# A change to a kernel

A Trainium2 kernel in raw Bass. Each change is traced through the code before it is run; then its result is given, and at the end why.

## The inputs

From the reference program:

~~~python
kernel_name = 'mk_seq_postln_d2_jaxref_r8_aa3fa8'
~~~

The reference program's inputs, by name, type and shape:

~~~text
L0_attn_x: float32 [4, 512, 128]
L0_attn_W_dkv: float32 [128, 32]
L0_attn_W_uk: float32 [32, 512]
L0_attn_W_uv: float32 [32, 512]
L0_attn_W_dq: float32 [128, 64]
L0_attn_W_uq: float32 [64, 512]
L0_attn_W_qr: float32 [64, 256]
L0_attn_W_kr: float32 [128, 32]
L0_attn_W_out: float32 [512, 128]
L0_attn_idx_wq: float32 [128, 256]
L0_attn_idx_wk: float32 [128, 64]
L0_attn_idx_w: float32 [4]
L0_attn_raw_delta: float32 [16]
L0_ffn_input_ids: int32 [2, 64]
L0_ffn_gate_w: float32 [16, 128]
L0_ffn_gate_b: float32 [16]
L0_ffn_w13: float32 [16, 128, 128]
L0_ffn_w2: float32 [16, 128, 64]
L0_ffn_w13_s: float32 [128, 128]
L0_ffn_w2_s: float32 [128, 64]
L1_attn_in_proj_w: float32 [512, 128]
L1_attn_conv_w: float32 [256, 1, 4]
L1_attn_conv_b: float32 [256]
L1_attn_x_proj_w: float32 [40, 256]
L1_attn_dt_proj_w: float32 [256, 8]
L1_attn_dt_proj_b: float32 [256]
L1_attn_A_log: float32 [256, 16]
L1_attn_D: float32 [256]
L1_attn_out_proj_w: float32 [128, 256]
L1_ffn_wg: float32 [128, 8]
L1_ffn_W: float32 [8, 128, 128]
L1_ffn_b: float32 [8, 128]
~~~

## The kernel

This version passes the check below. Parts that the changes do not touch are left out, as marked.

~~~python
from contextlib import ExitStack, contextmanager
import numpy as np
import concourse.bass as bass
from concourse import mybir
F32 = mybir.dt.float32
F16 = mybir.dt.float16
BF16 = mybir.dt.bfloat16
U32 = mybir.dt.uint32
ALU = mybir.AluOpType
ACT = mybir.ActivationFunctionType
AX = mybir.AxisListType
B, L, D = 4, 512, 128
P = 128
NT = L // P
NH, DH, DR, DC, DQ = 8, 64, 32, 32, 64
HALF = DR // 2
NIH = 4
TOPK, LW = 96, 64
NREM = TOPK - LW
NCOL = P // 4
SCALE = float(DH + DR) ** -0.5
NEG_TOP = -3.0e38
NEG = -1.0e30
NE, INTER, TOP_E = 16, 64, 4
ROUTE = 2.5
DI, DS, DCONV, DTR = 256, 16, 4, 8
# ... lines 27 to 31 left out
    def __init__(self, sem, per, unit=1, first=0):
        self.sem, self.per, self.unit, self.first, self.k = sem, per, unit, first, 0
    def up(self):
        self.k = self.k % self.per + 1
        return self.unit
    def now(self, b):
        return self.at(b, self.k)
    def at(self, b, k):
        row, ahead = b if isinstance(b, tuple) else (b, 0)
        return row * (self.per * self.unit) + (self.first + k + ahead * self.per) * self.unit
def index_width(i):
    return P * i + P - LW
def first_width(i):
    return TOPK if i == 0 else LW
def build(nc, x, w128, w64, consts, setup_c, out, at128, at64, atc, ats):
    with ExitStack() as ctx:
        def sb(name, shape, dt=F32):
            return ctx.enter_context(nc.sbuf_tensor(name, shape, dt))
        def semaphore(name):
            return ctx.enter_context(nc.semaphore(name))
        def signal(name, per, unit=1, first=0):
            s = Signal(semaphore(name), per, unit, first)
            signals[name] = s
            return s
        signals = {}
        bank = [ctx.enter_context(nc.psum_tensor(f"bank{n}", [P, 512], F32)) for n in range(8)]
# ... lines 58 to 75 left out
        def co(name):
            return piece(CO, atc, name)
        def once(name):
# ... lines 79 to 85 stand in the diff
        WQ = sb("WQ", [64, 2, 256])
        WVO = sb("WVO", [P, 2, D])
        trig = sb("trig", [P, 2, 9, HALF])
# ... lines 89 to 97 left out
        XT = sb("XT", [P, L])
        KI = sb("KI", [P, L])
        KT = sb("KT", [P, L])
# ... lines 101 to 115 stand in the diff
        SRd = sb("SRd", [P, 8, 32])
# ... lines 117 to 120 left out
        QA = sb("QA", [P, NH, 2, 32])
        QB = sb("QB", [P, NH, 2, 32])
        KD = QB[:, :, :, :].rearrange("p (n a) k c -> p n a (k c)", n=NT)
# ... lines 124 to 141 stand in the diff
        nml = sb("nml", [P, NH])
# ... lines 143 to 150 left out
        Y1 = sb("Y1", [P, NT, D])
# ... lines 152 to 164 left out
        SG = sb("SG", [P, 2, L])
# ... lines 166 to 171 left out
        U = sb("U", [P, 2, L])
# ... lines 173 to 185 left out
        mk_bf = sb("mk_bf", [P, NT, NE2], BF16)
# ... lines 187 to 198 stand in the diff
        s_load = semaphore("weights_loaded")
        s_later = semaphore("later_weights_loaded")
        set_v = Signal(semaphore("setup_vector"), SET_VEC)
        s_seta = semaphore("setup_scalar")
        s_setp = semaphore("setup_tensor")
        hold_dve, hold_pe = semaphore("hold_vector"), semaphore("hold_tensor")
        hold_pool, hold_sp = semaphore("hold_gpsimd"), semaphore("hold_sync")
# ... lines 206 to 210 left out
        vec = signal("vector_step", PER["vec"])
        vec2 = signal("vector_step_rest", PER["vec2"])
        vec_k = signal("vector_step_keys", PER["vec_k"])
        act_s = signal("scalar_step", PER["act"])
        act_k = signal("scalar_step_keys", PER["act_k"])
        act2 = signal("scalar_step_rest", PER["act2"])
# ... lines 217 to 221 left out
        kr_sp = signal("kr_logs_ready", 1)
# ... lines 223 to 229 stand in the diff
        q_ps = signal("q_in_psum", NT)
        q_sp = signal("q_logs_ready", NT)
        q_rows = signal("q_rows_ready", NT)
# ... lines 233 to 245 stand in the diff
        pr_ok = signal("picked_probs_ready", NT)
        pbd_ok = signal("picked_probs_spread", NT)
        ro_ps = signal("picked_out_in_psum", NT)
# ... lines 249 to 253 left out
        pl_ok = signal("local_probs_ready", 2 * NT)
        pt_ps = signal("local_probs_t_in_psum", 2 * NT)
        pt_sb = signal("local_probs_t_in_sbuf", 2 * NT)
# ... lines 257 to 353 left out
        @block.sync
# ... lines 355 to 370 stand in the diff
                    sp.wait_ge(ro_sb.sem, ro_sb.at(b, i + 1))
                    to = scr[i % 2].rearrange("(b x a) (h e) -> a b h x e", b=4, a=4, h=NH)
                    for a in range(4):
                        for bb in range(4):
                            p0 = 32 * a + 8 * bb
                            sp.dma_start(to[a, bb], RO[p0:p0 + 8, :, :]).then_inc(ro_st.sem, ro_st.up())
                    sp.wait_ge(ro_st.sem, ro_st.at(b, 16 * (i + 1)))
                    if i >= 1:
                        sp.wait_ge(on_ok.sem, on_ok.at(b, i))
                    sp.dma_start(RB[:, :, :].rearrange("p h e -> p (h e)"), scr[i % 2]).then_inc(rb_in.sem, rb_in.up())
# ... lines 381 to 431 left out
        def _(pe):
            mm = pe.matmul
            def turn(o, i_, k=P):
                return pe.transpose(o, i_, ident[0:k, 0:k])
# ... lines 436 to 447 left out
            def keys(b):
                pe.wait_ge(x_in.sem, x_in.at(b, 1))
                pe.sem_inc(hold_pe, 1)
                for i in range(NT):
                    m = turn(bank[0][:, i * P:(i + 1) * P], X[:, i, :])
                m.then_inc(xt_ps.sem, xt_ps.up())
                yield
# ... lines 455 to 461 stand in the diff
                pe.wait_ge(proj_sb.sem, proj_sb.at(b, 1))
                mm(bank[1][0:64, :], w("dq"), XT[:, :], start=True, stop=True).then_inc(proj_ps.sem, proj_ps.up())
# ... lines 464 to 472 left out
                pe.sem_inc(hold_pe, 1)
# ... lines 474 to 493 stand in the diff
                    yield
                    yield
                    pe.wait_ge(q_rows.sem, q_rows.at(b, i + 1))
                    pe.wait_ge(ix_relu.sem, ix_relu.at(b, 4 * i + 4))
                    pe.sem_inc(hold_pe, 1)
# ... lines 499 to 532 left out
                    def local_out(g):
# ... lines 534 to 538 left out
                        for hh in range(4):
                            h = 4 * g + hh
                            first = table[0:W0, 0, 0:DC] if i == 0 else prev_c[:, i - 1, :]
# ... lines 542 to 554 left out
                    yield
# ... lines 556 to 611 stand in the diff
                    yield
                    pe.wait_ge(pbd_ok.sem, pbd_ok.at(b, i + 1))
                    pe.sem_inc(hold_pe, 1)
# ... lines 615 to 621 stand in the diff
                yield
# ... lines 623 to 636 left out
            def rest(b, alone=False):
# ... lines 638 to 651 left out
                def second(p):
                    free = ht_ok if p < 8 else hu_ok
                    pe.wait_ge(free.sem, free.at(b, p + 1))
                    kk = P if p < 8 else 64
# ... lines 656 to 772 left out
        def _(act):
# ... lines 774 to 780 left out
            def keys(b):
                act.wait_ge(xt_ps.sem, xt_ps.at(b, 1))
                A(XT[:, :], bank[0][:, :], ACT.Copy).then_inc(xt_sb.sem, xt_sb.up())
                yield
                for k, dst in enumerate((KI[:, :], QI[:, 0, :], QI[:, 1, :], CQ[:, :])):
                    act.wait_ge(proj_ps.sem, proj_ps.at(b, k + 1))
                    src = bank[1][0:64, :] if k == 3 else bank[1 + k][:, :]
                    A(dst, src, ACT.Copy).then_inc(proj_sb.sem, proj_sb.up())
                act.wait_ge(kv_ps.sem, kv_ps.at(b, 1))
                kr = bank[0][:, 0:256].rearrange("p (n c) -> p n c", n=NT)[:, :, 32:64]
                softplus_logs(b, act_k, kr, [kr_e[:, s, :, :] for s in range(3)], kr_sp)
# ... lines 792 to 807 stand in the diff
                    softplus_logs(b, act_s, bank[0][:, 0:256], [q_e[:, s, :] for s in range(3)], q_sp)
# ... lines 809 to 814 left out
                    A(QBT[:, :, :].rearrange("p a c -> p (a c)"), bank[2][:, :], ACT.Copy).then_inc(qT_sb.sem, qT_sb.up())
                    if i == 0:
                        act.wait_ge(qT_ps.sem, qT_ps.at(b, 2))
                        A(QAT[:, :, :].rearrange("p a c -> p (a c)"), bank[3][:, :], ACT.Copy).then_inc(qT_sb.sem, qT_sb.up())
# ... lines 819 to 829 left out
                    def local_keys(g):
# ... lines 831 to 836 left out
                        A(PLT2[:, :, :].rearrange("p a c -> p (a c)"), bank[1][:, :], ACT.Copy).then_inc(pt_sb.sem, pt_sb.up())
                    local_probs(0)
                    yield
                    if i >= 1:
                        act.wait_ge(oT_ps.sem, oT_ps.at(b, i))
                        A(OT[:, :, :].rearrange("p a c -> p (a c)"), bank[4][:, 256:512], ACT.Copy).then_inc(oT_sb.sem, oT_sb.up())
                    local_keys(0)
                    local_probs(1)
# ... lines 845 to 867 stand in the diff
                    yield
                    act.wait_ge(ro_ps.sem, ro_ps.at(b, i + 1))
# ... lines 870 to 873 left out
                    A(RO[:, :, 0:DC], bank[1][:, 0:256].rearrange("p (x c) -> p x c", x=8), ACT.Copy).then_inc(ro_sb.sem, ro_sb.up())
# ... lines 875 to 999 left out
        def _(pool):
# ... lines 1001 to 1003 left out
            def tiles(b):
                pool.wait_ge(attn_done.sem, attn_done.at(b, 0))
                pool.wait_ge(x_in.sem, x_in.at(b, 1))
# ... lines 1007 to 1025 stand in the diff
                    yield
            def close(b):
# ... lines 1028 to 1059 left out
        def _(dve):
            TT, TS, STT, CP = dve.tensor_tensor, dve.tensor_scalar, dve.scalar_tensor_tensor, dve.tensor_copy
            def keys(b):
# ... lines 1063 to 1070 left out
                CP(table[:, :, 0:DC], kv[:, :, 0:DC])
                CP(prev_c[:, :, :], bank[0][0:64, 288:384].rearrange("p (n c) -> p n c", n=3))
# ... lines 1073 to 1080 stand in the diff
                               trig[:, s, 0:NT, :], ALU.mult)
                m.then_inc(vec_k.sem, vec_k.up())
                dve.wait_ge(vec_k.sem, vec_k.now(b))
                for k in range(2):
# ... lines 1085 to 1100 stand in the diff
                TT(mj[:, :], ml[:, :], RB[:, :, 32], ALU.max).then_inc(vec.sem, vec.up())
                dve.wait_ge(vec.sem, vec.now(b))
                TT(dm[:, 0, :], ml[:, :], mj[:, :], ALU.subtract)
                TT(dm[:, 1, :], RB[:, :, 32], mj[:, :], ALU.subtract).then_inc(dm_ok.sem, dm_ok.up())
                dve.wait_ge(dm_ok.sem, dm_ok.now(b))
            def merge_b(b, i):
# ... lines 1107 to 1109 left out
                TT(den[:, 1, :], RB[:, :, 33], em[:, 1, :], ALU.mult).then_inc(vec.sem, vec.up())
                dve.wait_ge(vec.sem, vec.now(b))
# ... lines 1112 to 1123 left out
            def merge_c(b, i):
                dve.wait_ge(at_ps.sem, at_ps.at(b, i + 1))
                dve.wait_ge(x_copied.sem, x_copied.at(b, 1))
                TT(Y1[:, i, :], bank[4][:, 0:P], Y1[:, i, :], ALU.add).then_inc(at_used.sem, at_used.up())
            def tiles(b):
                def rotate(dst, src, n, cos, sin, tc, tsn, done):
                    for s, tmp in ((cos, tc), (sin, tsn)):
                        m = TT(tmp.rearrange("p n (k c) -> p n k c", k=2), src.rearrange("p n (k c) -> p n k c", k=2),
                               s.unsqueeze(1).unsqueeze(1).to_broadcast([P, n, 2, HALF]), ALU.mult)
                    m.then_inc(vec.sem, vec.up())
                    dve.wait_ge(vec.sem, vec.now(b))
# ... lines 1135 to 1143 stand in the diff
                    for h in range(1, NIH):
                        dve.wait_ge(ix_relu.sem, ix_relu.at(b, 4 * i + h + 1))
                        STT(out=score[:, 0, 0:Wi], in0=relu_s[:, h, 0:Wi], scalar=w("idxw")[:, h:h + 1],
                                 in1=score[:, 0, 0:Wi], op0=ALU.mult, op1=ALU.add).then_inc(ix_used.sem, ix_used.up())
                        dve.wait_ge(ix_used.sem, ix_used.now(b))
                    lo = 0 if i == 0 else Wi - P
# ... lines 1150 to 1155 stand in the diff
                             in1=q_e[:, 2, :], op0=ALU.max, op1=ALU.add).then_inc(vec.sem, vec.up())
                    dve.wait_ge(vec.sem, vec.now(b))
                    CP(QA[:, :, 0, :], bank[0][:, 256:512].rearrange("p (h c) -> p h c", h=NH))
                    CP(QB[:, :, 0, :], bank[0][:, 256:512].rearrange("p (h c) -> p h c", h=NH))
# ... lines 1160 to 1176 stand in the diff
                            m = dve.tensor_reduce(ml[:, 4 * g + k:4 * g + k + 3:2],
                                                  bank[2 + k][:, :].rearrange("p (h c) -> p h c", h=2)[:, :, c0:224],
                                                  AX.X, ALU.max)
                        m.then_inc(vec.sem, vec.up())
                        dve.wait_ge(vec.sem, vec.now(b))
# ... lines 1182 to 1242 stand in the diff
                    if i == 0:
                        TT(SR[:, :, :], sp_, co("rmask"), ALU.add).then_inc(vec.sem, vec.up())
                        dve.wait_ge(vec.sem, vec.now(b))
# ... lines 1246 to 1248 left out
                    dve.tensor_reduce(RO[:, :, 32], sp_, AX.X, ALU.max).then_inc(vec.sem, vec.up())
                    dve.wait_ge(vec.sem, vec.now(b))
                    TT(SRd[:, :, :], sp_, RO[:, :, 32:33].to_broadcast([P, 8, 32]), ALU.subtract).then_inc(sr_d.sem, sr_d.up())
# ... lines 1252 to 1292 left out
            def rest(b, alone=False):
# ... lines 1294 to 1360 left out
                for j in range(2):
# ... lines 1362 to 1365 left out
                    for k in range(1, DCONV):
                        done = cv_ok if k == DCONV - 1 else vec2
# ... lines 1368 to 1516 left out
            dve.memset(ones_bf[:, :], 1.0)
# ... lines 1518 to 1524 stand in the diff
            CP(WQ[:, 0, :], wh("qr"))
            dve.wait_ge(s_seta, 2)
            TS(Aneg[:, :, :], Aneg[:, :, :], -1.0, None, ALU.mult).then_inc(set_v.sem, set_v.up())
            dve.wait_ge(set_v.sem, set_v.k)
            TS(dl[:, 1, :], dl[:, 0, :], 1.0, None, ALU.add).then_inc(set_v.sem, set_v.up())
            dve.wait_ge(set_v.sem, set_v.k)
            dve.reciprocal(dl[:, 2, :], dl[:, 1, :]).then_inc(set_v.sem, set_v.up())
            dve.wait_ge(set_v.sem, set_v.k)
            TS(dl[:, 3, :], dl[:, 2, :], -2.0 * np.pi, np.pi, ALU.mult, ALU.add).then_inc(set_v.sem, set_v.up())
            dve.wait_ge(set_v.sem, set_v.k)
# ... lines 1535 to 1544 left out
            TS(dl[:, 7, :], dl[:, 4, :], -1.0, None, ALU.mult).then_inc(set_v.sem, set_v.up())
            dve.wait_ge(set_v.sem, set_v.k)
# ... lines 1547 to 1551 left out
            TT(trig[:, 1, :, :], once("sinb"), cd, ALU.mult)
            TT(trig_t[:, 1, :, :], once("cosb"), sd, ALU.mult).then_inc(set_v.sem, set_v.up())
            dve.wait_ge(set_v.sem, set_v.k)
# ... lines 1555 to 1569 stand in the diff
    where, cols, off = {}, [], 0
    for name, a in pieces.items():
        a = np.asarray(a)
# ... lines 1573 to 1579 left out
def constants():
# ... lines 1581 to 1583 left out
    pos = np.zeros((P, 9), np.float32)
# ... lines 1585 to 1593 left out
    w192 = np.arange(192)[None, :] - 64
    lm[:, 1, 32:224][(w192 <= p) & (w192 >= p - (LW - 1))] = 0
    a, bb, xx, j = (np.arange(P) // 32)[:, None, None], (np.arange(P) // 8 % 4)[:, None, None], \
# ... lines 1597 to 1608 stand in the diff
    from concourse.bass_utils import run_bass_kernel_spmd as _run
    a = {k: np.asarray(v) for k, v in inputs.items()}
# ... lines 1611 to 1629 left out
    w64, at64 = pack({
        "qr": g("W_qr"), "uqT": g("W_uq").reshape(DQ, NH, DH).transpose(2, 1, 0),
        "ukT": g("W_uk").reshape(DC, NH, DH).transpose(2, 1, 0), "uvT": g("W_uv").reshape(DC, NH, DH).transpose(2, 1, 0),
# ... lines 1633 to 1639 stand in the diff
    nc = _bacc.Bacc("TRN2", target_bir_lowering=False, num_devices=1)
    aps = [nc.dram_tensor(k, v.shape, mybir.dt.from_np(v.dtype), kind="ExternalInput").ap() for k, v in arrays.items()]
    o = nc.dram_tensor("out", (B, L, D), F32, kind="ExternalOutput").ap()
# ... lines 1643 to 1646 left out
~~~

## The check

Each version is built for the chip and then run in the instruction-level simulator with its race detector on. The run must end, and the outputs must be finite and agree with the reference within bounds. A version can fail by a data race, a semaphore race, a deadlock, NaN or inf, wrong values, a read of memory that it has not written, or a refusal by the build. The simulator fills memory that was never written with NaN and refuses most reads of bytes that still belong to an earlier tile.

## Change 1, to the kernel above

~~~diff
--- before.py
+++ after.py
@@ -79,7 +79,6 @@
             return piece(CS, ats, name)
         ident = co("ident")
         ident_bf = sb("ident_bf", [P, P], BF16)
-        ident_h = sb("ident_h", [P, P], F16)
         tri_bf = sb("tri_bf", [P, P], BF16)
         ones_bf = sb("ones_bf", [P, P], BF16)
         lmask_bf = sb("lmask_bf", [P, 2, 224], BF16)
@@ -101,15 +100,15 @@
         QI = sb("QI", [P, 2, L])
         CQ = sb("CQ", [64, L])
         table = sb("table", [P, NT, 64])
-        tparts = sb("tparts", [P, NT, 3, 64], BF16)
+        T64 = XT[0:64, :]
+        RR = sb("RR", [64, NREM, 64])
         prev_c = sb("prev_c", [64, 3, DC])
         relu_s = sb("relu_s", [P, NIH, 448])
         score = sb("score", [P, 2, 448])
-        tres = score[:, :, :].rearrange("p a c -> p (a c)")[:, 0:512].rearrange("p (s n c) -> p s n c", s=2, n=NT)
         top = sb("top", [P, NREM])
         idx = sb("idx", [P, NREM], U32)
         idxT = sb("idxT", [P, NCOL], U32)
-        idxh = sb("idxh", [P, NCOL], F16)
+        rowT = sb("rowT", [P, 2, NCOL], U32)
         q_e = sb("q_e", [P, 3, 256])
         kr_e = q_e[:, :, 0:NT * DR].rearrange("p s (n c) -> p s n c", n=NT)
         SR = sb("SR", [P, 8, 32])
@@ -124,18 +123,14 @@
         QBT = sb("QBT", [P, 4, P])
         QT = sb("QT", [P, NH, 2, NCOL])
         QBD = sb("QBD", [P, NCOL, 2, 4, NH])
-        ib = sb("ib", [P, 2, 4 * P], F16)
-        onehot = sb("onehot", [P, 2, NT, 4 * P], BF16)
-        QAT = onehot[:, 1, :, :].rearrange("p n c -> p (n c)").bitcast(F32)[:, 0:4 * P].rearrange("p (a c) -> p a c", a=4)
-        G = sb("G", [P, NCOL, 64])
-        g_c = sb("g_c", [P, 8, DR])
-        g_s = sb("g_s", [P, 2, 8, DR])
-        GR = sb("GR", [P, 8, DR])
-        GT = sb("GT", [P, 2, NCOL, 32])
+        QAT = sb("QAT", [P, 4, P])
+        G = sb("G", [P, 2, NCOL, 64])
+        GT = sb("GT", [P, NCOL, 2, 32])
+        stage = GT[:, :, :, :].rearrange("p (a t) k c -> p a (t k c)", a=4)
         PBD = sb("PBD", [P, 8, 4, 4, NH])
         RO = sb("RO", [P, 8, 34])
         RB = sb("RB", [P, NH, 34])
-        PL = relu_s[:, 0:2, :].rearrange("p a (b c) -> p (a b) c", b=2)
+        PL = sb("PL", [P, 4, 224])
         PLT1 = sb("PLT1", [TOPK, 4, P])
         PLT2 = sb("PLT2", [P, 4, P])
         ml = sb("ml", [P, NH])
@@ -187,12 +182,13 @@
         keep = sb("keep", [P, NT, NE2])
         gate = sb("gate", [P, NT, NE2])
         csum = sb("csum", [P, NE2])
-        SG_turn = (SG, G[:, 0:2 * L // 64, :].rearrange("p (k n) c -> p k (n c)", k=2))
+        SG_turn = (SG, G[:, 0, 0:2 * L // 64, :].rearrange("p (k n) c -> p k (n c)", k=2))
         HT_turn = (HT[:, :], KI[:, :])
         gated = big[:, 0, :, :].rearrange("p j (e d) -> p (j e) d", e=4)
         gsum = big[:, 1, 0, 0:D]
         GTs = CT[0:NE2, :]
         OUT = CV[:, :, :].rearrange("p j t -> p (j t)")[:, 0:NT * D].rearrange("p (n d) -> p n d", n=NT)
+        key_rows = nc.dram_tensor("key_rows", [L * NREM, 64], F32, kind="Internal").ap()
         scr = nc.dram_tensor("rows_bounce", [2, P, NH * 34], F32, kind="Internal").ap()
         comb_rows = nc.dram_tensor("comb_rows", [NE, L], F32, kind="Internal").ap()
         bc_rows = nc.dram_tensor("bc_rows", [2 * DS, L], F32, kind="Internal").ap()
@@ -223,7 +219,12 @@
         kv_in = signal("kv_dup_ready", 1)
         kt_ps = signal("kt_in_psum", 1)
         kt_sb = signal("kt_in_sbuf", 1)
-        parts_ok = signal("table_parts_ready", 1)
+        table_ok = signal("table_ready", 1)
+        tt_ps = signal("table_t_in_psum", 1)
+        tt_sb = signal("table_t_in_sbuf", 1)
+        tr_ps = signal("turned_rows_in_psum", 4 * NT)
+        tr_sb = signal("turned_rows_in_sbuf", 4 * NT)
+        tr_st = signal("turned_rows_stored", NT, 16)
         ix_ps = signal("index_scores_in_psum", 4 * NT)
         ix_relu = signal("index_relu_ready", 4 * NT)
         ix_used = signal("index_relu_used", 4 * NT)
@@ -233,13 +234,7 @@
         qT_ps = signal("qt_in_psum", NT + 1)
         qT_sb = signal("qt_in_sbuf", NT + 1)
         idx_ok = signal("idx_columns_ready", NT)
-        ib_ps = signal("idx_spread_in_psum", 8 * NT)
-        ib_sb = signal("idx_spread_in_sbuf", 8 * NT)
-        oh_ok = signal("onehot_round_ready", 8 * NT)
-        g_round = signal("rows_round_in_psum", 8 * NT)
-        g_sb = signal("rows_in_sbuf", 4 * NT)
-        g_sin = signal("rows_sin_ready", 4 * NT)
-        g_rot = signal("rows_turned", 4 * NT)
+        g_in = [[signal(f"picked_rows_{c}_in_slot_{k}", 4 * NT, 16) for c in range(4)] for k in range(2)]
         gt_ok = signal("picked_keys_ready", NT)
         sr_ps = signal("picked_scores_in_psum", NT)
         sr_d = signal("picked_scores_shifted", NT)
@@ -355,16 +350,26 @@
         def _(sp):
             def load(b):
                 sp.dma_start(X[:, :, :], x[b].rearrange("(n p) d -> p n d", p=P)).then_inc(x_in.sem, x_in.up())
+            def store_turned(b, kt):
+                sp.wait_ge(tr_sb.sem, tr_sb.at(b, 4 * kt + 4))
+                sp.dma_start(key_rows.rearrange("(n p j) c -> n p (j c)", n=NT, p=P)[kt],
+                             GT[:, :, :, :].rearrange("p t k c -> p (t k c)")).then_inc(tr_st.sem, tr_st.up())
             def keys(b):
                 for _ in range(KEY_PHASES):
                     yield
             def tiles(b, last=False):
+                store_turned(b, 0)
                 if not last:
                     sp.wait_ge(x_copied.sem, x_copied.at(b, 1))
                     sp.sem_inc(hold_sp, 1)
                     load(b + 1)
-                for i in range(NT):
-                    for _ in range(TILE_PHASES - 1):
+                yield
+                for i in range(NT):
+                    for _ in range(6):
+                        yield
+                    if i + 1 < NT:
+                        store_turned(b, i + 1)
+                    for _ in range(TILE_PHASES - 7):
                         yield
                     if i == 0:
                         sp.wait_ge(attn_done.sem, attn_done.at(b, 0))
@@ -455,7 +460,6 @@
                 pe.wait_ge(xt_sb.sem, xt_sb.at(b, 1))
                 if isinstance(b, tuple):
                     pe.wait_ge(ro_sb.sem, ro_sb.at(b[0], NT))
-                    pe.wait_ge(g_sb.sem, g_sb.at(b[0], 4 * NT))
                 mm(bank[1][:, :], w("wk2"), XT[:, :], start=True, stop=True).then_inc(proj_ps.sem, proj_ps.up())
                 mm(bank[2][:, :], w("wq")[:, 0:P], XT[:, :], start=True, stop=True).then_inc(proj_ps.sem, proj_ps.up())
                 mm(bank[3][:, :], w("wq")[:, P:2 * P], XT[:, :], start=True, stop=True).then_inc(proj_ps.sem, proj_ps.up())
@@ -474,20 +478,36 @@
                 for i in range(NT):
                     m = turn(bank[1][:, i * P:(i + 1) * P], KD[:, i, :, :].rearrange("p a c -> p (a c)"))
                 m.then_inc(kt_ps.sem, kt_ps.up())
-                yield
+                for i in range(NT):
+                    m = turn(bank[2][0:64, i * P:(i + 1) * P], table[:, i, :])
+                m.then_inc(tt_ps.sem, tt_ps.up())
+                yield
+            def turned_rows(b, kt):
+                pe.wait_ge(tt_sb.sem, tt_sb.at(b, 1))
+                if kt == 0:
+                    pe.wait_ge(kt_sb.sem, kt_sb.at(b, 1))
+                for a in range(4):
+                    if a >= 2:
+                        pe.wait_ge(tr_sb.sem, tr_sb.at(b, 4 * kt + a - 1))
+                    mm(bank[2 + a % 2][:, :], T64[:, kt * P:(kt + 1) * P],
+                       RR[:, 8 * a:8 * a + 8, :].rearrange("p j c -> p (j c)"), start=True, stop=True).then_inc(tr_ps.sem, tr_ps.up())
+            def index_scores(b, i):
+                Wi = index_width(i)
+                for h in range(NIH):
+                    if h >= 2:
+                        pe.wait_ge(tr_sb.sem, tr_sb.at(b, 4 * i + h + 1))
+                    o = 64 * (h % 2)
+                    mm(bank[h][:, 0:Wi], QI[o:o + 64, h // 2, i * P:(i + 1) * P], KI[o:o + 64, 0:Wi],
+                                  start=True, stop=True).then_inc(ix_ps.sem, ix_ps.up())
             def tiles(b):
+                turned_rows(b, 0)
+                index_scores(b, 0)
+                yield
                 for i in range(NT):
                     Wi, W0 = index_width(i), first_width(i)
                     c0 = 96 - W0
-                    if i == 0:
-                        pe.wait_ge(kt_sb.sem, kt_sb.at(b, 1))
-                    else:
+                    if i >= 1:
                         pe.wait_ge(ro_sb.sem, ro_sb.at(b, i))
-                        pe.wait_ge(g_sb.sem, g_sb.at(b, 4 * i))
-                    for h in range(NIH):
-                        o = 64 * (h % 2)
-                        mm(bank[h][:, 0:Wi], QI[o:o + 64, h // 2, i * P:(i + 1) * P], KI[o:o + 64, 0:Wi],
-                                      start=True, stop=True).then_inc(ix_ps.sem, ix_ps.up())
                     pe.wait_ge(ix_relu.sem, ix_relu.at(b, 4 * i + 1))
                     mm(bank[0][:, :], CQ[:, i * P:(i + 1) * P], WQ[:, :, :].rearrange("p a c -> p (a c)"),
                                  start=True, stop=True).then_inc(q_ps.sem, q_ps.up())
@@ -556,56 +576,24 @@
                     local_out(0)
                     local_turn(1)
                     yield
-                    def spread(r):
-                        if r < 2:
-                            pe.wait_ge(pt_sb.sem, pt_sb.at(b, 2 * i + 2))
-                            pe.wait_ge(idx_ok.sem, idx_ok.at(b, i + 1))
-                        else:
-                            pe.wait_ge(ib_sb.sem, ib_sb.at(b, 8 * i + r - 1))
-                        for q in range(4):
-                            t = 4 * r + q
-                            m = mm(bank[r % 2][:, q * P:(q + 1) * P], idxh[:, t:t + 1].to_broadcast([P, P]),
-                                   ident_h[:, :], start=True, stop=True)
-                        m.then_inc(ib_ps.sem, ib_ps.up())
-                    def pick(r):
-                        c = r // 2
-                        pe.wait_ge(oh_ok.sem, oh_ok.at(b, 8 * i + r + 1))
-                        if r % 2 == 0:
-                            if c >= 2:
-                                pe.wait_ge(g_sb.sem, g_sb.at(b, 4 * i + c - 1))
-                            else:
-                                pe.wait_ge(pl_ok.sem, pl_ok.at(b, 2 * i + 2))
-                        for q in range(4):
-                            for kt in range(i + 1):
-                                kk = 64 if kt == i else P
-                                for part in range(3):
-                                    m = mm(bank[2 + c % 2][:, (4 * (r % 2) + q) * 64:(4 * (r % 2) + q + 1) * 64],
-                                           onehot[0:kk, r % 2, kt, q * P:(q + 1) * P],
-                                           tparts[0:kk, kt, part, :], start=(kt == 0 and part == 0),
-                                           stop=(kt == i and part == 2))
-                        m.then_inc(g_round.sem, g_round.up())
-                    spread(0)
                     local_out(1)
-                    spread(1)
-                    yield
-                    if i == 0:
-                        pe.wait_ge(parts_ok.sem, parts_ok.at(b, 1))
-                    for c in range(4):
-                        pick(2 * c)
-                        if c < 3:
-                            spread(2 * c + 2)
-                        pick(2 * c + 1)
-                        if c < 3:
-                            spread(2 * c + 3)
-                        yield
+                    if i + 1 < NT:
+                        turned_rows(b, i + 1)
+                        index_scores(b, i + 1)
+                    yield
+                    yield
+                    yield
+                    yield
+                    yield
                     pe.wait_ge(gt_ok.sem, gt_ok.at(b, i + 1))
-                    pe.wait_ge(ib_sb.sem, ib_sb.at(b, 8 * i + 8))
+                    if i + 1 < NT:
+                        pe.wait_ge(ix_relu.sem, ix_relu.at(b, 4 * i + 8))
                     pe.sem_inc(hold_pe, 1)
                     for t in range(NCOL):
                         xx, a = t // 4, t % 4
                         for kind in range(2):
                             m = mm(bank[0][32 * a:32 * a + 32, 32 * xx:32 * xx + 32],
-                                   QBD[:, t, kind, :, :].rearrange("p b h -> p (b h)"), GT[:, kind, t, :],
+                                   QBD[:, t, kind, :, :].rearrange("p b h -> p (b h)"), GT[:, t, kind, :],
                                    start=(kind == 0), stop=(kind == 1))
                     m.then_inc(sr_ps.sem, sr_ps.up())
                     yield
@@ -615,7 +603,7 @@
                     for t in range(NCOL):
                         xx, a = t // 4, t % 4
                         m = mm(bank[1][32 * a:32 * a + 32, 32 * xx:32 * xx + 32],
-                               PBD[:, xx, a, :, :].rearrange("p b h -> p (b h)"), G[:, t, 0:DC], start=True, stop=True)
+                               PBD[:, xx, a, :, :].rearrange("p b h -> p (b h)"), G[:, i % 2, t, 0:DC], start=True, stop=True)
                     m.then_inc(ro_ps.sem, ro_ps.up())
                     yield
             def merges(b):
@@ -792,16 +780,29 @@
                 yield
                 act.wait_ge(kt_ps.sem, kt_ps.at(b, 1))
                 A(KT[:, :], bank[1][:, :], ACT.Copy).then_inc(kt_sb.sem, kt_sb.up())
-                yield
+                act.wait_ge(tt_ps.sem, tt_ps.at(b, 1))
+                A(T64, bank[2][0:64, :], ACT.Copy).then_inc(tt_sb.sem, tt_sb.up())
+                yield
+            def turned_rows(b, kt):
+                for a in range(4):
+                    act.wait_ge(tr_ps.sem, tr_ps.at(b, 4 * kt + a + 1))
+                    if kt >= 1:
+                        act.wait_ge(tr_st.sem, tr_st.at(b, kt))
+                    A(stage[:, a, :], bank[2 + a % 2][:, :], ACT.Copy).then_inc(tr_sb.sem, tr_sb.up())
+            def index_relu(b, i):
+                Wi = index_width(i)
+                for h in range(NIH):
+                    act.wait_ge(ix_ps.sem, ix_ps.at(b, 4 * i + h + 1))
+                    if i >= 1:
+                        act.wait_ge(ix_used.sem, ix_used.at(b, 4 * i + h - 3))
+                    A(relu_s[:, h, 0:Wi], bank[h][:, 0:Wi], ACT.Relu).then_inc(ix_relu.sem, ix_relu.up())
             def tiles(b):
-                for i in range(NT):
-                    Wi, W0 = index_width(i), first_width(i)
+                turned_rows(b, 0)
+                index_relu(b, 0)
+                yield
+                for i in range(NT):
+                    W0 = first_width(i)
                     c0 = 96 - W0
-                    for h in range(NIH):
-                        act.wait_ge(ix_ps.sem, ix_ps.at(b, 4 * i + h + 1))
-                        if i >= 1:
-                            act.wait_ge(ix_used.sem, ix_used.at(b, 4 * i + h - 3))
-                        A(relu_s[:, h, 0:Wi], bank[h][:, 0:Wi], ACT.Relu).then_inc(ix_relu.sem, ix_relu.up())
                     act.wait_ge(q_ps.sem, q_ps.at(b, i + 1))
                     if i >= 1:
                         act.wait_ge(q_rows.sem, q_rows.at(b, i))
@@ -845,23 +846,14 @@
                     yield
                     local_keys(1)
                     yield
-                    def spread(r):
-                        act.wait_ge(ib_ps.sem, ib_ps.at(b, 8 * i + r + 1))
-                        if r >= 2:
-                            act.wait_ge(oh_ok.sem, oh_ok.at(b, 8 * i + r - 1))
-                        A(ib[:, r % 2, :], bank[r % 2][:, :], ACT.Copy).then_inc(ib_sb.sem, ib_sb.up())
-                    spread(0)
-                    spread(1)
-                    yield
-                    for c in range(4):
-                        if c < 3:
-                            spread(2 * c + 2)
-                            spread(2 * c + 3)
-                        act.wait_ge(g_round.sem, g_round.at(b, 8 * i + 2 * c + 2))
-                        if i >= 1 and c == 0:
-                            act.wait_ge(ro_ps.sem, ro_ps.at(b, i))
-                        A(G[:, 8 * c:8 * c + 8, :].rearrange("p a c -> p (a c)"), bank[2 + c % 2][:, :], ACT.Copy).then_inc(g_sb.sem, g_sb.up())
-                        yield
+                    if i + 1 < NT:
+                        turned_rows(b, i + 1)
+                        index_relu(b, i + 1)
+                    yield
+                    yield
+                    yield
+                    yield
+                    yield
                     yield
                     act.wait_ge(sr_d.sem, sr_d.at(b, i + 1))
                     A(PR[:, :, :], SRd[:, :, :], ACT.Exp, scale=SCALE).then_inc(pr_ok.sem, pr_ok.up())
@@ -1007,19 +999,26 @@
                 pool.wait_ge(xt_ps.sem, xt_ps.at(b, 1))
                 pool.sem_inc(hold_pool, 1)
                 pool.tensor_copy(Y1[:, :, :], X[:, :, :]).then_inc(x_copied.sem, x_copied.up())
-                for i in range(NT):
-                    for _ in range(7):
+                def gather(i, c):
+                    pool.wait_ge(idx_ok.sem, idx_ok.at(b, i + 1))
+                    pool.wait_ge(tr_st.sem, tr_st.at(b, i + 1))
+                    if i >= 2:
+                        pool.wait_ge(ro_ps.sem, ro_ps.at(b, i - 1))
+                    pool.sem_inc(hold_pool, 1)
+                    for t in range(8 * c, 8 * c + 8):
+                        pool.indirect_dma_start(out=G[:, i % 2, t, :], out_offset=None, in_=key_rows[0:(i + 1) * P * NREM, :],
+                                                in_offset=bass.IndirectOffsetOnAxis(ap=rowT[:, i % 2, t:t + 1], axis=0)).then_inc(g_in[i % 2][c].sem, g_in[i % 2][c].up())
+                for c in range(4):
+                    gather(0, c)
+                yield
+                for i in range(NT):
+                    for _ in range(9):
                         yield
                     for c in range(4):
-                        pool.wait_ge(g_sb.sem, g_sb.at(b, 4 * i + c + 1))
-                        if 4 * i + c >= 2:
-                            pool.wait_ge(g_rot.sem, g_rot.at(b, 4 * i + c - 1))
-                        sn = trig[:, 1, 8, :].unsqueeze(1).to_broadcast([P, 8, HALF])
-                        part = G[:, 8 * c:8 * c + 8, :]
-                        pool.tensor_tensor(g_s[:, c % 2, :, 0:HALF], part[:, :, DC:DC + HALF], sn, ALU.mult)
-                        pool.tensor_tensor(g_s[:, c % 2, :, HALF:DR], part[:, :, DC + HALF:64], sn, ALU.mult).then_inc(g_sin.sem, g_sin.up())
+                        if i + 1 < NT:
+                            gather(i + 1, c)
                         yield
-                    for _ in range(TILE_PHASES - 11):
+                    for _ in range(TILE_PHASES - 13):
                         yield
             def merges(b):
                 for _ in range(MERGE_PHASES):
@@ -1073,8 +1072,8 @@
                 for k in range(2):
                     CP(KD[:, :, k, 0:DC], kv[:, :, 0:DC])
                 STT(out=table[:, :, DC:64], in0=kv[:, :, DC:64], scalar=0.0, in1=kr_e[:, 2, :, :],
-                         op0=ALU.max, op1=ALU.add).then_inc(vec_k.sem, vec_k.up())
-                dve.wait_ge(vec_k.sem, vec_k.now(b))
+                         op0=ALU.max, op1=ALU.add).then_inc(table_ok.sem, table_ok.up())
+                dve.wait_ge(table_ok.sem, table_ok.now(b))
                 for s in range(2):
                     for hf in range(2):
                         m = TT(krot[:, s, :, HALF * hf:HALF * hf + HALF], table[:, :, DC + HALF * hf:DC + HALF * hf + HALF],
@@ -1085,16 +1084,6 @@
                     TT(KD[:, :, k, DC:DC + HALF], krot[:, 0, :, 0:HALF], krot[:, 1, :, HALF:DR], ALU.subtract)
                     m = TT(KD[:, :, k, DC + HALF:64], krot[:, 0, :, HALF:DR], krot[:, 1, :, 0:HALF], ALU.add)
                 m.then_inc(kv_in.sem, kv_in.up())
-                CP(tparts[:, :, 0, :], table[:, :, :]).then_inc(vec_k.sem, vec_k.up())
-                dve.wait_ge(vec_k.sem, vec_k.now(b))
-                TT(tres[:, 0, :, :], table[:, :, :], tparts[:, :, 0, :], ALU.subtract).then_inc(vec_k.sem, vec_k.up())
-                dve.wait_ge(vec_k.sem, vec_k.now(b))
-                CP(tparts[:, :, 1, :], tres[:, 0, :, :]).then_inc(vec_k.sem, vec_k.up())
-                dve.wait_ge(vec_k.sem, vec_k.now(b))
-                TT(tres[:, 1, :, :], tres[:, 0, :, :], tparts[:, :, 1, :], ALU.subtract).then_inc(vec_k.sem, vec_k.up())
-                dve.wait_ge(vec_k.sem, vec_k.now(b))
-                CP(tparts[:, :, 2, :], tres[:, 1, :, :]).then_inc(parts_ok.sem, parts_ok.up())
-                dve.wait_ge(parts_ok.sem, parts_ok.now(b))
                 yield
             def merge_a(b, i):
                 dve.wait_ge(rb_in.sem, rb_in.at(b, i + 1))
@@ -1135,9 +1124,8 @@
                     TT(dst[:, :, 0:HALF], tc[:, :, 0:HALF], tsn[:, :, HALF:DR], ALU.subtract)
                     TT(dst[:, :, HALF:DR], tc[:, :, HALF:DR], tsn[:, :, 0:HALF], ALU.add).then_inc(done.sem, done.up())
                     dve.wait_ge(done.sem, done.now(b))
-                for i in range(NT):
-                    Wi, W0 = index_width(i), first_width(i)
-                    c0 = 96 - W0
+                def index_sum(i):
+                    Wi = index_width(i)
                     dve.wait_ge(ix_relu.sem, ix_relu.at(b, 4 * i + 1))
                     TS(score[:, 0, 0:Wi], relu_s[:, 0, 0:Wi], w("idxw")[:, 0:1], None, ALU.mult).then_inc(ix_used.sem, ix_used.up())
                     dve.wait_ge(ix_used.sem, ix_used.now(b))
@@ -1150,6 +1138,31 @@
                     mask = co("top0") if i == 0 else co("top1")
                     TT(score[:, 0, lo:Wi], score[:, 0, lo:Wi], mask, ALU.add).then_inc(vec.sem, vec.up())
                     dve.wait_ge(vec.sem, vec.now(b))
+                def top8(i, r):
+                    Wi = index_width(i)
+                    cur, nxt = score[:, r % 2, 0:Wi], score[:, (r + 1) % 2, 0:Wi]
+                    dve.sem_inc(hold_dve, 1)
+                    dve.max(top[:, 8 * r:8 * r + 8], cur).then_inc(vec.sem, vec.up())
+                    dve.wait_ge(vec.sem, vec.now(b))
+                    dve.sem_inc(hold_dve, 1)
+                    m = dve.max_index(idx[:, 8 * r:8 * r + 8], top[:, 8 * r:8 * r + 8], cur)
+                    if r < 3:
+                        m = dve.match_replace(nxt, top[:, 8 * r:8 * r + 8], cur, NEG_TOP)
+                    m.then_inc(vec.sem, vec.up())
+                    dve.wait_ge(vec.sem, vec.now(b))
+                def row_numbers(i):
+                    dve.transpose(idxT[:, :], idx[:, :]).then_inc(vec.sem, vec.up())
+                    dve.wait_ge(vec.sem, vec.now(b))
+                    TS(rowT[:, i % 2, :], idxT[:, :], float(NREM), co("rank"), ALU.mult, ALU.add).then_inc(idx_ok.sem, idx_ok.up())
+                    dve.wait_ge(idx_ok.sem, idx_ok.now(b))
+                index_sum(0)
+                for r in range(4):
+                    top8(0, r)
+                row_numbers(0)
+                yield
+                for i in range(NT):
+                    W0 = first_width(i)
+                    c0 = 96 - W0
                     yield
                     dve.wait_ge(q_sp.sem, q_sp.at(b, i + 1))
                     STT(out=muq[:, :, :].rearrange("p h c -> p (h c)"), in0=bank[0][:, 0:256], scalar=0.0,
@@ -1160,17 +1173,6 @@
                     rotate(QA[:, :, 1, :], muq[:, :, :], NH, trig[:, 0, i, :], trig[:, 1, i, :], qr_c[:, :, :], qr_s[:, :, :], vec)
                     rotate(QB[:, :, 1, :], muq[:, :, :], NH, trig[:, 0, 4 + i, :], trig[:, 1, 4 + i, :], qr_c[:, :, :], qr_s[:, :, :], q_rows)
                     yield
-                    def top8(r):
-                        cur, nxt = score[:, r % 2, 0:Wi], score[:, (r + 1) % 2, 0:Wi]
-                        dve.sem_inc(hold_dve, 1)
-                        dve.max(top[:, 8 * r:8 * r + 8], cur).then_inc(vec.sem, vec.up())
-                        dve.wait_ge(vec.sem, vec.now(b))
-                        dve.sem_inc(hold_dve, 1)
-                        m = dve.max_index(idx[:, 8 * r:8 * r + 8], top[:, 8 * r:8 * r + 8], cur)
-                        if r < 3:
-                            m = dve.match_replace(nxt, top[:, 8 * r:8 * r + 8], cur, NEG_TOP)
-                        m.then_inc(vec.sem, vec.up())
-                        dve.wait_ge(vec.sem, vec.now(b))
                     def local_max(g):
                         dve.wait_ge(sl_ps.sem, sl_ps.at(b, 2 * i + g + 1))
                         for k in range(2):
@@ -1182,61 +1184,46 @@
                         TS(nml[:, 4 * g:4 * g + 4], ml[:, 4 * g:4 * g + 4], -SCALE, None, ALU.mult).then_inc(ml_ok.sem, ml_ok.up())
                     if i >= 1:
                         merge_a(b, i - 1)
-                    top8(0)
-                    if i >= 1:
                         merge_b(b, i - 1)
                     yield
                     local_max(0)
-                    top8(1)
-                    top8(2)
-                    yield
-                    top8(3)
-                    dve.transpose(idxT[:, :], idx[:, :]).then_inc(vec.sem, vec.up())
+                    yield
+                    local_max(1)
+                    dve.transpose(QT[:, :, :, :], QA[:, :, :, :]).then_inc(vec.sem, vec.up())
                     dve.wait_ge(vec.sem, vec.now(b))
-                    CP(idxh[:, :], idxT[:, :]).then_inc(idx_ok.sem, idx_ok.up())
-                    dve.wait_ge(idx_ok.sem, idx_ok.now(b))
-                    local_max(1)
+                    yield
                     if i >= 1:
                         merge_c(b, i - 1)
-                    yield
-                    yield
-                    dve.transpose(QT[:, :, :, :], QA[:, :, :, :]).then_inc(vec.sem, vec.up())
-                    dve.wait_ge(vec.sem, vec.now(b))
                     for bb in range(4):
                         m = CP(QBD[32 * bb:32 * bb + 32, :, :, bb, :].rearrange("p t k h -> p k h t"),
                                QT[32 * bb:32 * bb + 32, :, :, :].rearrange("p h k t -> p k h t"))
                     yield
-                    def onehots(r):
-                        dve.wait_ge(ib_sb.sem, ib_sb.at(b, 8 * i + r + 1))
-                        if 8 * i + r >= 2:
-                            dve.wait_ge(g_round.sem, g_round.at(b, 8 * i + r - 1))
-                        for kt in range(i + 1):
-                            kk = 64 if kt == i else P
-                            m = TS(onehot[0:kk, r % 2, kt, :], ib[0:kk, r % 2, :], co("pos")[0:kk, kt:kt + 1], None,
-                                   ALU.is_equal)
-                        m.then_inc(oh_ok.sem, oh_ok.up())
+                    if i + 1 < NT:
+                        index_sum(i + 1)
+                    yield
+                    if i + 1 < NT:
+                        top8(i + 1, 0)
+                        top8(i + 1, 1)
+                    yield
+                    if i + 1 < NT:
+                        top8(i + 1, 2)
+                        top8(i + 1, 3)
+                        row_numbers(i + 1)
+                    yield
                     def turned(c):
-                        dve.wait_ge(g_sb.sem, g_sb.at(b, 4 * i + c + 1))
-                        part = G[:, 8 * c:8 * c + 8, :]
-                        TT(g_c[:, :, :].rearrange("p x (k c) -> p x k c", k=2),
-                                part[:, :, DC:64].rearrange("p x (k c) -> p x k c", k=2),
-                                trig[:, 0, 8, :].unsqueeze(1).unsqueeze(1).to_broadcast([P, 8, 2, HALF]), ALU.mult).then_inc(vec.sem, vec.up())
-                        dve.wait_ge(vec.sem, vec.now(b))
-                        dve.wait_ge(g_sin.sem, g_sin.at(b, 4 * i + c + 1))
-                        TT(GR[:, :, 0:HALF], g_c[:, :, 0:HALF], g_s[:, c % 2, :, HALF:DR], ALU.subtract)
-                        TT(GR[:, :, HALF:DR], g_c[:, :, HALF:DR], g_s[:, c % 2, :, 0:HALF], ALU.add).then_inc(g_rot.sem, g_rot.up())
-                        dve.wait_ge(g_rot.sem, g_rot.now(b))
-                        dve.transpose(GT[:, 0, 8 * c:8 * c + 8, :], part[:, :, 0:DC])
+                        rows_in = g_in[i % 2][c]
+                        dve.wait_ge(rows_in.sem, rows_in.at(b, 8 * (i // 2) + 8))
                         done = gt_ok if c == 3 else vec
-                        dve.transpose(GT[:, 1, 8 * c:8 * c + 8, :], GR[:, :, :]).then_inc(done.sem, done.up())
+                        dve.transpose(GT[:, 8 * c:8 * c + 8, :, :], G[:, i % 2, 8 * c:8 * c + 8, :]).then_inc(done.sem, done.up())
                         dve.wait_ge(done.sem, done.now(b))
-                    for c in range(4):
-                        onehots(2 * c)
-                        onehots(2 * c + 1)
-                        if c >= 1:
-                            turned(c - 1)
-                        yield
+                    if i + 1 < NT:
+                        dve.wait_ge(tr_st.sem, tr_st.at(b, i + 2))
+                    turned(0)
+                    turned(1)
+                    yield
+                    turned(2)
                     turned(3)
+                    yield
                     yield
                     dve.wait_ge(sr_ps.sem, sr_ps.at(b, i + 1))
                     sp_ = bank[0][:, 0:256].rearrange("p (x j) -> p x j", x=8)
@@ -1518,7 +1505,7 @@
             dve.memset(cum_bf[:, :], 0.0)
             dve.wait_ge(s_load, 64)
             CP(ident_bf[:, :], ident)
-            CP(ident_h[:, :], ident)
+            dve.memset(RR[:, :, :], 0.0)
             CP(tri_bf[:, :], once("tri"))
             CP(lmask_bf[:, :, :], once("lmask"))
             TS(dtb2[:, :], w("dtb"), 2.0, None, ALU.mult)
@@ -1555,15 +1542,32 @@
             TT(trig[:, 0, :, :], trig[:, 0, :, :], trig_t[:, 0, :, :], ALU.subtract)
             TT(trig[:, 1, :, :], trig[:, 1, :, :], trig_t[:, 1, :, :], ALU.add).then_inc(set_v.sem, set_v.up())
             dve.wait_ge(set_v.sem, set_v.k)
+            rank_trig = Y1[:, :, :].rearrange("p n d -> p (n d)")[:, 0:64].rearrange("p (s k c) -> p s k c", s=2, k=2)
+            rank_turn = Y1[:, :, :].rearrange("p n d -> p (n d)")[:, 64:128].rearrange("p (s j) -> p s j", s=2)
+            swapped = U[32:64, :, :].rearrange("p a c -> p (a c)").rearrange("p (j c) -> p j c", j=NREM)
+            for k in range(2):
+                m = CP(rank_trig[:, :, k, :], trig[:, :, 8, :])
+            m.then_inc(set_v.sem, set_v.up())
+            dve.wait_ge(set_v.sem, set_v.k)
+            dve.transpose(rank_turn, rank_trig).then_inc(set_v.sem, set_v.up())
+            dve.wait_ge(set_v.sem, set_v.k)
+            CP(RR[0:32, :, 0:32], co("ident")[0:32, 0:32].unsqueeze(1).to_broadcast([32, NREM, 32]))
+            TT(RR[32:64, :, 32:64], rank_turn[32:64, 0, :].unsqueeze(2).to_broadcast([32, NREM, 32]),
+               co("ident")[32:64, 32:64].unsqueeze(1).to_broadcast([32, NREM, 32]), ALU.mult)
+            TT(swapped, rank_turn[32:64, 1, :].unsqueeze(2).to_broadcast([32, NREM, 32]),
+               once("swap")[32:64, :].unsqueeze(1).to_broadcast([32, NREM, 32]), ALU.mult).then_inc(set_v.sem, set_v.up())
+            dve.wait_ge(set_v.sem, set_v.k)
+            TT(RR[32:64, :, 32:64], RR[32:64, :, 32:64], swapped, ALU.add).then_inc(set_v.sem, set_v.up())
+            dve.wait_ge(set_v.sem, set_v.k)
             assert set_v.k == SET_VEC
             dve.sem_inc(attn_done.sem, 1)
             dve.sem_inc(rest_done.sem, 1)
             rows_loop(keys, tiles, merges, close, rest, dve.Fori)
         for name, s in signals.items():
             assert s.k == s.per, f"{name} rises {s.k} times in a batch row, not {s.per}"
-PER = {"vec": 129, "vec2": 54, "vec_k": 6, "act": 8, "act2": 33, "act_k": 2}
+PER = {"vec": 113, "vec2": 54, "vec_k": 1, "act": 8, "act2": 33, "act_k": 2}
 SET_SIN = 5
-SET_VEC = 9
+SET_VEC = 13
 KEY_PHASES, TILE_PHASES, MERGE_PHASES = 3, 14, 2
 ROUTE_PHASES, EXPERT_PHASES, NORM_PHASES, SCAN_IN_PHASES, SCAN_OUT_PHASES, TOP1_PHASES = 2, 19, 1, 9, 1, 10
 def pack(pieces, rows):
@@ -1597,12 +1601,16 @@
         np.arange(8)[None, :, None], np.arange(32)[None, None, :]
     t = 32 * bb + 4 * xx + a
     f = np.float32
+    swap = np.zeros((P, 32), f)
+    for k in range(HALF):
+        swap[k::32, k + HALF] = 1
+        swap[k + HALF::32, k] = -1
     return {
         "ident": np.eye(P, dtype=f), "tri": (p < c).astype(f), "lmask": lm,
         "top0": np.where(c[:, 0:64] <= p - 64, 0, NEG_TOP).astype(f), "top1": np.where(c <= p, 0, NEG_TOP).astype(f),
         "rmask": np.where(j <= t - LW, 0, NEG).astype(f),
         "cosb": np.cos(ang).astype(f), "sinb": np.sin(ang).astype(f),
-        "pos": (p + P * np.arange(NT)[None, :]).astype(f), "iota": np.broadcast_to(np.arange(NE), (P, NE)).astype(f),
+        "rank": (p % 32).astype(f), "swap": swap, "iota": np.broadcast_to(np.arange(NE), (P, NE)).astype(f),
     }
 def kernel(**inputs):
     import concourse.bacc as _bacc
@@ -1633,7 +1641,7 @@
         "out": g("W_out").reshape(NH, DH, D).transpose(1, 0, 2),
     }, 64)
     every = constants()
-    first = ("tri", "lmask", "cosb", "sinb")
+    first = ("tri", "lmask", "cosb", "sinb", "swap")
     consts, atc = pack({k: v for k, v in every.items() if k not in first}, P)
     setup_c, ats = pack({k: every[k] for k in first}, P)
     arrays = {"x": np.ascontiguousarray(g("x")), "w128": w128, "w64": w64, "consts": consts, "setup_c": setup_c}
~~~

### Trace

1. Hunks in order.
- Buffers: `ident_h`, `tparts`, `idxh`, `ib`, `onehot`, `g_c`, `g_s`, `GR`, `tres` go. New: `T64` (a view of `XT`), `RR`, `rowT`, and own storage for `QAT` and `PL`. `G` gets two slots, `GT` becomes [P, NCOL, 2, 32], and `stage` is a view of it. New DRAM: `key_rows`.
- Signals: eight go. `table_ok`, `tt_*`, `tr_*` and eight `g_in` come.
- Sync: `store_turned`, plus a prologue phase.
- PE: table transposes into bank 2, `turned_rows` in banks 2/3, `index_scores` one tile ahead in banks 0..3; one-hot work gone.
- ACT: matching copies and relus. Pool: indirect gathers. DVE: index sum and top-8 one tile ahead, one wide transpose per chunk.
- Setup: builds `RR`. Constants: `rank`, `swap`, PER, SET_VEC.

2. Is the arithmetic the same? `RR[0:32, :, 0:32]` is identity. `rank_turn[32+q, s, j]` is `rank_trig[32+j, s, q]`, so it holds cos/sin of rank j at column q%16. `swap[k, k+16] = 1` gives out[k+16] += sin*x[k], and `swap[k+16, k] = -1` gives out[k] -= sin*x[k+16]. The removed code had `g_c - g_s` and `g_c + g_s` in those halves. The unwritten quarters of `RR` are zero from the memset. Equal.

3. Row numbers: `idxT[32bb+j, t]` is the j-th pick of query 32bb+t. `rowT = idxT*32 + p%32`. The store view `(n p j) c` puts key n*128+p, rank j at row key*32+j. Match. Values are at most 511*32+31 = 16383, exact in fp32.

4. Can a gather go out of bounds? In tile 0, partitions below 64 have all 64 scores masked. Each becomes -3e38 exactly, equal to NEG_TOP, so `max_index` still finds matches below 64. For tile i, indices lie below 128i+64, inside `key_rows[0:(i+1)*P*NREM]`. Closed.

5. Who writes those DRAM rows first? `gather` waits `tr_st.at(b, i + 1)`: i+1 stores, kt = 0..i, at 16 each. Can two stores share the count? Store kt+1 needs `tr_sb`, whose ACT copy waits `tr_st.at(b, kt + 1)`. One is in flight at a time, so a full multiple of 16 means landed. Store i+1 touches rows past gather i's slice. In the next row, store 0 depends on PE's new `tr_ps`, issued after PE consumed the last `gt_ok`, hence after all gathers.

6. `GT` as staging. ACT writes `stage` after `tr_ps` for kt = i+1; on PE those matmuls follow tile i-1's `sr_ps` reads, and the Trainium skill says matmuls complete in program order. DVE overwrites `GT` only after `tr_st.at(b, i + 2)`, which covers store i+1. At i = 3 there is no new store, and tile 2 already waited for 4. The stage shape is 4 x 512 = 2048 = 32*64. Closed.

7. `T64` over `XT`. ACT writes it after `tt_ps`, behind all key-phase reads of `XT` on PE. Next row's write of `XT` follows `xt_ps`, behind `turned_rows(b, 3)` on PE. Banks 2 and 3 were drained before `kv_in`, since ACT's logarithms follow the four projection copies.

8. PSUM during tile i. Does `turned_rows(i+1)` overwrite local scores still being read? The removed `pick` waited `pl_ok.at(b, 2*i+2)`. `local_turn(1)` transposes those probabilities; its wait is left out, but its operand is what `pl_ok` marks, and DVE's `ml_ok` precedes that. Banks 0/1: removed `spread(0)` waited `pt_sb.at(b, 2*i+2)`; `local_out(1)` now runs first and reads PLT1/PLT2, its wait being in left-out lines. Within the new work, a = 2 waits `tr_sb` 4kt+1, h = 2 waits 4i+3, h = 3 waits 4i+4: each bank's previous copy. The score matmul on bank 0 waits `ix_relu.at(b, 4*i+8)`, freeing all four.

9. `relu_s`: relu (i+1, h) waits `ix_used` 4i+h+1, exactly tile i's use. `PL` no longer lives there, so the early relus cannot hit it.

10. `G` and `rowT` slots. Gather i>=2 waits `ro_ps.at(b, i - 1)`, tile i-2's last read. DVE waits 8*(i//2)+8: tile 0 and 1 at 8, tile 2 and 3 at 16, times 16. Eight DMAs share one semaphore, but the wait asks for the full total. `rowT` slot (i+1)%2 is rewritten in tile i after `turned` of tile i-1 received those gathers. `SG_turn` lies in slot 0; the next row's gather needs ACT and PE work of that row, but the readers in `rest` are left out.

11. Counts. `vec`: each tile loses four, 129-16 = 113. `vec_k`: four part steps and the table step go, 6-5 = 1. Setup gains four, 9+4 = 13. `g_in`: 2 tiles x 8 = 16 = 4*NT. `tr_ps` 16, `tr_st` 4. All agree.

12. Phases. PE: five yields replace one plus four. ACT likewise. DVE: six up to QBD, then index sum 7, top-8 8 and 9, `turned` 10 and 11, blank 12, two more. Pool: 9+4+1 = 14. Sync: 6+7 and the final one. Counting back from 14, PE and ACT turned rows sit in segment 7, where the sync store and `index_sum` sit too. Gathers are in 10..13, after `row_numbers` in 9, and are used a tile later. No wait points to a later segment.

13. In the prologue, PE needs `tr_sb` from ACT, ACT needs `tr_ps`, sync needs `tr_sb`, Pool needs `idx_ok` and `tr_st`, and DVE needs `ix_relu`. No cycle. `store_turned(b, 0)` before `x_copied` is harmless: Pool copies X before its gathers.

14. Setup hazards. `Y1` scratch: Pool's copy waits `attn_done`, raised after the last set_v wait. `RR` writes follow the memset on the in-order engine with completed waits between. Two-input operands start at partition 32 alike. `swapped` needs 32*32 = 1024 = 2*512 elements. Where `CS` is placed is left out.

15. Legality. `dve.transpose(rank_turn, rank_trig)` has [P,2,32] against [P,2,2,16], and the `GT` one [P,8,2,32] against [P,8,64]: equal counts, and flat 32-wide blocks land where `GT[:, t, kind, :]` is read. The Trainium skill does not say whether a builder compares ranks. Transposed table goes [128,64] to [64,128] with full identity. The indirect DMA is issued from Pool, as the Trainium skill requires.

16. Space: removed 32576 bytes, added 8192+256+2048+16384+8192+3584 = 38656, so about 6 KiB growth; the total cannot be formed.

17. No fault is found. The riskiest access is `GT` shared by staging, store and transposes, closed by `dve.wait_ge(tr_st.sem, tr_st.at(b, i + 2))`, ACT's own wait `tr_st.at(b, kt)` and PE order. Remaining doubt is the transpose operand ranks, space, and aliases in left-out lines. The forecast is a pass.

Verdict before the run: it passes the check (chance of passing: 76 in 100).

### Result

The version passed the check. It also gave the right result on a Trainium2 chip.

## Why change 1 passed

A near version failed with a semaphore race:

~~~text
SemaphoreRace: Pool (I-7366) increments semaphore 144:picked_rows_0_landed from 128 to 144 and is not ordered after DVE (I-9516)'s wait for it >= 128, which can be met by Pool (I-7262) (incremented it to 16), Pool (I-7265) (incremented it to 32), Pool (I-7268) (incremented it to 48), Pool (I-7271) (incremented it to 64), Pool (I-7274) (incremented it to 80), Pool (I-7277) (incremented it to 96), Pool (I-7280) (incremented it to 112), Pool (I-7283) (incremented it to 128) and also by Pool (I-7265) (incremented it to 32), Pool (I-7268) (incremented it to 48), Pool (I-7271) (incremented it to 64), Pool (I-7274) (incremented it to 80), Pool (I-7277) (incremented it to 96), Pool (I-7280) (increme [cut]
~~~

From that version to this one (the hunks that bear on the fault; 2 others are left out):

~~~diff
--- before.py
+++ after.py
@@ -235,5 +235,5 @@
         qT_sb = signal("qt_in_sbuf", NT + 1)
         idx_ok = signal("idx_columns_ready", NT)
-        g_in = [signal(f"picked_rows_{c}_landed", 8 * NT, 16) for c in range(4)]
+        g_in = [[signal(f"picked_rows_{c}_in_slot_{k}", 4 * NT, 16) for c in range(4)] for k in range(2)]
         gt_ok = signal("picked_keys_ready", NT)
         sr_ps = signal("picked_scores_in_psum", NT)
@@ -1005,7 +1005,8 @@
                     if i >= 2:
                         pool.wait_ge(ro_ps.sem, ro_ps.at(b, i - 1))
+                    pool.sem_inc(hold_pool, 1)
                     for t in range(8 * c, 8 * c + 8):
-                        pool.indirect_dma_start(out=G[:, i % 2, t, :], out_offset=None, in_=key_rows[:, :],
-                                                in_offset=bass.IndirectOffsetOnAxis(ap=rowT[:, i % 2, t:t + 1], axis=0)).then_inc(g_in[c].sem, g_in[c].up())
+                        pool.indirect_dma_start(out=G[:, i % 2, t, :], out_offset=None, in_=key_rows[0:(i + 1) * P * NREM, :],
+                                                in_offset=bass.IndirectOffsetOnAxis(ap=rowT[:, i % 2, t:t + 1], axis=0)).then_inc(g_in[i % 2][c].sem, g_in[i % 2][c].up())
                 for c in range(4):
                     gather(0, c)
@@ -1210,5 +1212,6 @@
                     yield
                     def turned(c):
-                        dve.wait_ge(g_in[c].sem, g_in[c].at(b, 8 * i + 8))
+                        rows_in = g_in[i % 2][c]
+                        dve.wait_ge(rows_in.sem, rows_in.at(b, 8 * (i // 2) + 8))
                         done = gt_ok if c == 3 else vec
                         dve.transpose(GT[:, 8 * c:8 * c + 8, :, :], G[:, i % 2, 8 * c:8 * c + 8, :]).then_inc(done.sem, done.up())
~~~

The easiest place to break is the completion count of the gathers. `for c in range(4)` issues tile i+1's eight DMAs per chunk while DVE may not yet have met its wait for tile i. The near version used one semaphore per chunk, `g_in[c]`, for all tiles. DVE's wait for >= 128 (8 DMAs x 16) is tile 0's; the increment from 128 to 144 is the ninth, tile 1's first. Nothing orders it after the wait or after the increments that the wait counts, so mixed increments can meet 128. The rule is in the message, and the Trainium skill's DMA page warns of the same: two DMAs in flight on one semaphore can fill each other's count.

The passing version gives each slot its own semaphore, `g_in[i % 2][c]`, waited at `8 * (i // 2) + 8`. Tile 1 counts on slot 1. Tile 2 returns to slot 0 only after `pool.wait_ge(ro_ps.sem, ro_ps.at(b, i - 1))`, and PE's output matmuls for tile 0 lie behind `gt_ok`, which DVE raises after its slot 0 waits. In the next row, `idx_ok` comes from DVE after its tile 2 and 3 waits.

`GT` reuse is kept by `dve.wait_ge(tr_st.sem, tr_st.at(b, i + 2))`, by ACT's own wait `tr_st.at(b, kt)` before its copies into `stage`, and by PE order. The near version also read `key_rows[:, :]`; its message does not concern that.

The trace in hindsight. The forecast was right. Step 10 decided the gather count, but argued only that "the wait asks for the full total". That holds for the near version too; what matters is that no later tile's increment can arrive first, which the slot split and the `ro_ps` wait give. Step 10 quoted both without joining them.

Step 16 holds. The removed 32576 bytes include the old `G` and the old `GT` (8192 each), and the added 38656 include their new forms, so the growth is 6080 bytes per partition, constants aside.

Steps 8, 10 and 14 rested partly on left-out lines. The result settles the operand ranks of the transposes, the space and the left-out aliases.

To carry over. When gathers are issued a tile ahead into alternating slots, check for each completion wait that the next DMA on the same semaphore cannot be issued before that wait is met, or else not before the DMAs that it counts have completed; asking for the full total is not enough.
